# A change to a kernel

A Trainium2 kernel in raw Bass. Each change is traced through the code before it is run; then its result is given, and at the end why.

## The inputs

From the reference program:

~~~python
kernel_name = 'mk_flamingo_gated_d1_seqx_r8_f94d82'
~~~

The reference program's inputs, by name, type and shape:

~~~text
x: float32 [64, 128, 128]
ctx_1024: float32 [64, 77, 128]
g_xattn: float32 [1]
g_ffn: float32 [1]
L0_xattn_Wk: float32 [128, 128]
L0_xattn_Wq: float32 [128, 128]
L0_xattn_Wv: float32 [128, 128]
L0_ffn_sim_matrix: float32 [128, 16]
L0_ffn_gates: float32 [16]
L0_ffn_q_proj: float32 [16, 128, 128]
L0_ffn_k_proj: float32 [16, 128, 128]
L0_ffn_v_proj: float32 [16, 128, 128]
L0_ffn_o_proj: float32 [16, 128, 128]
~~~

## The kernel

This version passes the check below. Parts that the changes do not touch are left out, as marked.

~~~python
from contextlib import ExitStack
import concourse.bass as bass
from concourse import mybir
ALU = mybir.AluOpType
ACT = mybir.ActivationFunctionType
F32 = mybir.dt.float32
F16 = mybir.dt.float16
U32 = mybir.dt.uint32
I32 = mybir.dt.int32
AX_X = mybir.AxisListType.X
P = 128
G = 4
Q, K, V, O = range(4)
EPS = 1e-5
X_UP = 4096.0
W_UP = 16384.0
W_SLOTS = 4
F_SLOTS = 4
Z_SLOTS = 8
G_SLOTS = 3
LEAD = 4
O_READY = 7
Y_FIRST = 8
X_HEAD = 3
GATE_STEPS = 12
EXP_AT = 8
QUAD = 4
PAIRS_Y = 8
Y_PAIRS = ((0, 0, True), (0, 2, True), (1, 0, False), (1, 2, True),
           (2, 0, True), (2, 2, True), (3, 0, True), (3, 2, False))
Y_PAIRS_LAST = ((0, 0, True), (0, 2, False), (1, 0, True), (1, 2, False),
                (2, 0, True), (3, 0, True), (2, 2, True), (3, 2, True))
ADDS = 2 * QUAD
def flamingo_gated_moe_attention(nc, x, ctx_in, g_xattn, g_ffn, Wk, Wq, Wv, sim_matrix, gates,
                                 q_proj, k_proj, v_proj, o_proj, out):
    B, T, C = x.shape
    _, S, _ = ctx_in.shape
    E = sim_matrix.shape[1]
    assert T == P and C == P and E == 16 and B % G == 0
    NG = B // G
    N = G * P
    X_LOADS = [0, G, 2 * G, B // 4, B // 2, 3 * B // 4, B]
    RSQRT_C = float(P) ** -0.5
    PAIRS = E // 2
    with ExitStack() as ctx:
        def sb(name, shape, dt=F32):
            return ctx.enter_context(nc.sbuf_tensor(name, shape, dt))
        def psum(name):
            return ctx.enter_context(nc.psum_tensor(name, [P, N], F32))
        def sem(name):
            return ctx.enter_context(nc.semaphore(name))
        x_all = sb("x_all", [P, B, C])
        ctx_g = sb("ctx_g", [S, G, C])
        w_hi = sb("w_hi", [P, 4, E, P], F16)
        w_lo = sb("w_lo", [P, 4, E, P], F16)
        stage = sb("stage", [P, 4, E, P])
        zq = sb("zq", [P, 2, Z_SLOTS, N], F16)
# ... lines 58 to 125 left out
        blk_rows = nc.dram_tensor("blk_rows", [3, 4, 32, N], F32, kind="Internal").ap()
# ... lines 127 to 131 left out
        w_rows = nc.dram_tensor("w_rows", [NG, E * G, P], F32, kind="Internal").ap()
# ... lines 133 to 148 left out
        oT_p = psum("oT_p")
# ... lines 150 to 234 left out
        oT_hi_done = sem("oT_hi_done")
        oT_lo_done = sem("oT_lo_done")
        w_out_done = sem("w_out_done")
        y_ps = sem("y_ps")
# ... lines 239 to 242 left out
        def wait(eng, s, count):
            if count > 0:
                eng.wait_ge(s, count)
        def cap(groups):
            return min(groups, NG)
        def has(g):
            return 0 <= g < NG
        def passes(body):
            for i in range(NG + 2):
                body(i)
        def zq_at(i, s):
            g, e = (i, s + LEAD) if s < E - LEAD else (i + 1, s - E + LEAD)
            return [(g, e)] if has(g) else []
        END_Y_BANKS = ((y0, oT_p), (m0, m1), (acc[Q], acc[K]), (acc[V], x2T_p))
        def end_fill(g, p):
            return g == NG - 2 and p >= PAIRS_Y // 2
        def y_banks(g, p):
            if g == NG - 1:
                return END_Y_BANKS[p % 4]
            return END_Y_BANKS[2 + p % 2] if end_fill(g, p) else END_Y_BANKS[0]
        def y_pairs(g):
            return Y_PAIRS_LAST if g == NG - 1 else Y_PAIRS
        def y_at(i, s):
            if s % 2 == 1 or i >= NG:
                return []
            g, p = (i - 1, (s - Y_FIRST) // 2) if s >= Y_FIRST else (i - 2, (s + E - Y_FIRST) // 2)
            return [(g, p)] if has(g) else []
        def on_dve(g, p):
            return y_pairs(g)[p][2]
        def dve_pairs(g, p):
            return 6 * g + sum(pair[2] for pair in y_pairs(g)[:p])
        def pool_pairs(g, p):
            return 2 * g + sum(not pair[2] for pair in y_pairs(g)[:p])
        def wait_y_read(eng, g, p):
            if on_dve(g, p):
                wait(eng, y_added, ADDS * (dve_pairs(g, p) + 1))
            else:
                wait(eng, y_scaled, 2 * pool_pairs(g, p) + 2)
        def wait_y_summed(eng, g, p):
            b = y_pairs(g)[p][1]
            same = [n for n in range(p) if y_pairs(g)[n][1] == b and (g < NG - 1 or on_dve(g, n))]
            if not same:
                wait(eng, x1_done, g + 1)
            elif on_dve(g, same[-1]):
                wait(eng, y_added, ADDS * (dve_pairs(g, same[-1]) + 1))
            else:
                wait(eng, y_pool_added, ADDS * (pool_pairs(g, same[-1]) + 1))
        def wait_zq_low(eng, g, e):
            wait(eng, zq_lo_pool, E * g + e + 1)
        def wait_used(eng, g, e, used, last):
            if e == E - 1:
                wait(eng, last, g + 1)
            else:
                wait(eng, used, (E - 1) * g + e + 1)
        def before(g, e, slots):
            return (g, e - slots) if e >= slots else (g - 1, E + e - slots)
        def rows(t, g, b):
            return t[:, bass.ds(G * g + b, 1), :].rearrange("p a c -> p (a c)")
        def tok(b):
            return slice(b * P, (b + 1) * P)
        MAX_AT, SHARE_AT = (0, 2), ((0, 4), (0, 6))
        HIGH_AT = (0, 9)
        LOW_AT = (0, 11)
        @block.sync
        def _(sp):
# ... lines 308 to 310 left out
            def load_x(c):
                seqs = slice(X_LOADS[c], X_LOADS[c + 1])
                sp.dma_start(x_all[:, seqs, :], x_v[:, seqs, :]).then_inc(x_in[c], 16)
# ... lines 314 to 317 left out
            def load_weights(m, w):
                sp.dma_start(stage[:, m], w.rearrange("e c h -> c e h")).then_inc(proj_in[m], 16)
            def load_context(g):
                sp.wait_ge(ctxT_ps, g)
                sp.dma_start(ctx_g[:], c_v[:, bass.ds(G * g, G), :]).then_inc(ctx_loaded, 16)
            def blocks_out(n, src, done):
                sp.dma_start(blk_rows[n].rearrange("i t r -> (i t) r"),
                             src[:].rearrange("p j b n -> p (j b n)")).then_inc(done, 16)
            def blocks_in(n, dst, done):
                for j in range(4):
                    sp.dma_start(dst[32 * j:32 * (j + 1)].rearrange("t i b n -> t i (b n)"),
                                 blk_rows[n, :, :, P * j:P * (j + 1)].rearrange("i t r -> t i r")).then_inc(done, 16)
            def weight_rows(g):
                wait(sp, wT_sb, g + 1)
                sp.dma_start(w_rows[bass.ds(g, 1)].rearrange("a r n -> (a r) n"), wT[:]).then_inc(w_rows_in, 16)
                wait(sp, w_rows_in, 16 * g + 16)
            def spread(g, j, ring, done, full_done):
                wait(sp, full_done, E * g + 2 * (j - W_SLOTS + 1))
                src = w_rows[bass.ds(g, 1), 2 * G * j:2 * G * (j + 1), :].rearrange("a r n -> (a r n)")
                sp.dma_start(ring[:, j % W_SLOTS].rearrange("p e n -> p (e n)"),
                             src.partition_broadcast(P)).then_inc(done[j % W_SLOTS], 16)
            def spread_q(g, j):
                if has(g):
                    spread(g, j, wq_bc, wq_in, zq_full_done)
            def store(g):
                wait(sp, y_added, ADDS * 6 * (g + 1) + (1 if g == NG - 1 else 0))
                wait(sp, y_pool_added, ADDS * 2 * (g + 1))
                sp.dma_start(o_v[:, bass.ds(G * g, G), :], x_all[:, bass.ds(G * g, G), :]).then_inc(out_stored, 16)
# ... lines 346 to 360 left out
            def body(i):
                g1, g2, gc, gd = i + 2, i + 1, i - 1, i - 2
                for s in range(E):
                    if s in (2, 4):
# ... lines 365 to 396 left out
                    if s == 12:
                        spread_q(g2, 3)
                    if s == 11 and has(gd):
                        store(gd)
                    if s == 14:
                        spread_q(g2, 4)
# ... lines 403 to 408 left out
        def _(pool):
# ... lines 410 to 420 left out
            def setup_norms():
                pool.wait_ge(prep_dve, 3)
                nc.gpsimd.tensor_tensor(sim_nrm[:], sim_sq[:], plus_half[:], ALU.pow).then_inc(nrm_root, 1)
            def first_rstd(g):
                wait(pool, bn1_done, 2 * g + 2)
                wait(pool, xn_done, g)
                nc.gpsimd.tensor_scalar(shift1[:], mv1[:, :, 0], -1.0, None, ALU.mult)
                nc.gpsimd.tensor_scalar(rstd1[:], mv1[:, :, 1], EPS, None, ALU.add).then_inc(rstd1_step, 1)
                wait(pool, rstd1_step, 3 * g + 1)
                nc.gpsimd.tensor_tensor(rstd1[:], rstd1[:], minus_half[:], ALU.pow).then_inc(rstd1_step, 1)
                wait(pool, rstd1_step, 3 * g + 2)
                nc.gpsimd.tensor_tensor(shift1[:], shift1[:], rstd1[:], ALU.mult).then_inc(rstd1_step, 1)
            def second_rstd(g):
                wait(pool, bn2_done, 2 * g + 2)
                wait(pool, x2_done, g)
                nc.gpsimd.tensor_scalar(shift2[:], mv2[:, :, 0], -1.0, None, ALU.mult)
                nc.gpsimd.tensor_scalar(rstd2[:], mv2[:, :, 1], EPS, None, ALU.add).then_inc(rstd2_step, 1)
                wait(pool, rstd2_step, 3 * g + 1)
                nc.gpsimd.tensor_tensor(rstd2[:], rstd2[:], minus_half[:], ALU.pow).then_inc(rstd2_step, 1)
                wait(pool, rstd2_step, 3 * g + 2)
                nc.gpsimd.tensor_tensor(shift2[:], shift2[:], rstd2[:], ALU.mult).then_inc(rstd2_step, 1)
            def second_norm(g):
                wait(pool, rnorm_done, g)
                nc.gpsimd.tensor_scalar(norm2[:], mv2[:, :, 1], float(C), None, ALU.mult).then_inc(norm_step, 1)
                wait(pool, norm_step, 3 * g + 1)
                nc.gpsimd.tensor_tensor(norm2[:], norm2[:], plus_half[:, 0:G], ALU.pow).then_inc(norm_step, 1)
                wait(pool, norm_step, 3 * g + 2)
                nc.gpsimd.tensor_tensor(norm2[:], norm2[:], rstd2[:], ALU.mult).then_inc(norm_step, 1)
            def zq_low(g, e):
                wait(pool, zq_hi_done, E * g + e + 1)
                nc.gpsimd.tensor_tensor(zq[:, 1, e % Z_SLOTS, :], zq_full[:, e % F_SLOTS, :],
                                        zq[:, 0, e % Z_SLOTS, :], ALU.subtract).then_inc(zq_lo_pool, 1)
            def y_pool_add(g, p):
                k, b0, _ = y_pairs(g)[p]
                n = pool_pairs(g, p)
                wait(pool, y_scaled, 2 * n + 2)
                if g < NG - 1:
                    wait_y_summed(pool, g, p)
                for j in range(QUAD):
                    for b in range(2):
                        wait(pool, y_pool_added, ADDS * n + 2 * j + b - 1)
                        total = rows(x_all, g, b0 + b) if g < NG - 1 else y_rest[:, b, :]
                        nc.gpsimd.tensor_tensor(total, y_sc[:, n % 2, b, j, :], total,
                                                ALU.add).then_inc(y_pool_added, 1)
            def head():
                first_rstd(0)
                setup_norms()
                second_rstd(0)
                second_norm(0)
                first_rstd(1)
                for e in range(LEAD):
                    zq_low(0, e)
                first_rstd(2)
            def body(i):
                g1, g2, gc, gd = i + 2, i + 1, i - 1, i - 2
                for s in range(E):
                    if s == 0 and has(g2):
                        second_rstd(g2)
                    for g, e in zq_at(i, s):
                        zq_low(g, e)
                    if s == 1 and has(g2):
                        second_norm(g2)
                    if s == 11 and has(g1 + 1):
                        first_rstd(g1 + 1)
                    if s == 14 and has(gc) and i < NG:
                        y_pool_add(gc, 2)
                    if s == 8 and has(gd) and i <= NG:
                        y_pool_add(gd, 7)
                    if i == NG and s == 12:
                        y_pool_add(gc, 1)
                        y_pool_add(gc, 3)
            head()
            passes(body)
        @block.scalar
        def _(act):
            act.dma_start(gx[:], g_xattn.partition_broadcast(P)).then_inc(small_in, 16)
            act.dma_start(gf[:], g_ffn.partition_broadcast(P)).then_inc(small_in, 16)
            act.dma_start(gates_b[:], gates.partition_broadcast(P)).then_inc(small_in, 16)
            act.dma_start(wv_sb[:], Wv).then_inc(small_in, 16)
            act.dma_start(sim_sb[:], sim_matrix).then_inc(small_in, 16)
            def constants():
                act.wait_ge(small_in, 16 * 5)
                nc.scalar.activation(sig[:], gates_b[:], ACT.Sigmoid)
                nc.scalar.activation(tanh_x[:], gx[:], ACT.Tanh)
                nc.scalar.activation(tanh_f[:], gf[:], ACT.Tanh).then_inc(tanh_done, 1)
                act.wait_ge(tanh_done, 1)
                act.wait_ge(prep_pe, 2)
                nc.scalar.activation(wvT[:], acc[K][:, 0:P], ACT.Copy, scale=tanh_x[:]).then_inc(wvT_done, 1)
                nc.scalar.activation(exp_0[:], tanh_f[:], ACT.Exp)
            def weight_high(m):
                act.wait_ge(scales_done, 1 if m < O else 2)
                nc.scalar.activation(w_hi[:, m], stage[:, m], ACT.Copy, scale=w_up[:, m:m + 1]).then_inc(hi_done, 1)
            def zq_high(g, e):
                wait(act, zq_full_done, E * g + e + 1)
                wait_used(act, *before(g, e, Z_SLOTS), zq_used, acc_ps[V])
                nc.scalar.activation(zq[:, 0, e % Z_SLOTS, :], zq_full[:, e % F_SLOTS, :],
                                     ACT.Copy).then_inc(zq_hi_done, 1)
            def y_scale(g, p):
                k, b0, _ = y_pairs(g)[p]
                n = pool_pairs(g, p)
                wait(act, w_out_done, 2 * g + 2)
                wait(act, y_ps, PAIRS_Y * g + p + 1)
                wait(act, y_pool_added, ADDS * (n - 1))
                for b, bank in ((1, y_banks(g, p)[1]), (0, y_banks(g, p)[0])):
                    for j in range(QUAD):
                        e = QUAD * k + j
                        last = nc.scalar.activation(y_sc[:, n % 2, b, j, :], bank[:, tok(j)], ACT.Copy,
                                                    scale=w_out[:, g % 2, e, b0 + b:b0 + b + 1])
                    last.then_inc(y_scaled, 1)
            def x2_norm(g):
                wait(act, rstd2_step, 3 * g + 3)
                wait(act, x2T_ps, g)
                for b in range(G):
                    last = nc.scalar.activation(x2[:, b, :], rows(x_all, g, b), ACT.Identity,
                                                bias=shift2[:, b:b + 1], scale=rstd2[:, b:b + 1])
                last.then_inc(x2_done, 1)
            def x2T_out(g):
                wait(act, x2T_ps, g + 1)
                wait(act, x2T_moved, g)
                wait(act, logit_ps, g)
                nc.scalar.activation(x2T[:], m0[:], ACT.Copy, scale=X_UP).then_inc(x2T_sb, 1)
            def x_norm(g):
                wait(act, rstd1_step, 3 * g + 3)
                if g <= X_HEAD:
                    wait(act, xnT_ps, g)
                else:
                    wait(act, xn_blk_done, g - X_HEAD)
                for b in range(G):
                    last = nc.scalar.activation(xn[:, b, :], rows(x_all, g, b), ACT.Identity,
                                                bias=shift1[:, b:b + 1], scale=rstd1[:, b:b + 1])
                last.then_inc(xn_done, 1)
            def xnT_out(g):
                wait(act, xscore_ps, g)
                if g < X_HEAD:
                    wait(act, xnT_ps, g + 1)
                    nc.scalar.activation(xnT[:], (acc[Q] if g == 1 else m0)[:], ACT.Copy).then_inc(xnT_sb, 1)
                else:
                    wait(act, xn_mix_in, 64 * (g - X_HEAD + 1))
                    nc.scalar.activation(xnT[:].rearrange("p (b i n) -> p b i n", b=G, n=32),
                                         xn_mix[:].rearrange("p i b n -> p b i n"), ACT.Copy).then_inc(xnT_sb, 1)
            def gate_exps(g):
                wait(act, gate_arg_done, g + 1)
                nc.scalar.activation(gate_e[:], gate_arg[:], ACT.Exp).then_inc(gate_exp, 1)
            def ctxT_out(g):
                wait(act, ctxT_ps, g + 1)
                wait(act, vx_ps, g)
                nc.scalar.activation(ctxT[:], m1[:, 0:G * S], ACT.Copy).then_inc(ctxT_sb, 1)
            def kxT_out(g):
                wait(act, kxT_ps, g + 1)
                wait(act, xscore_ps, g)
                nc.scalar.activation(kxT[:], m1[:, 0:G * S], ACT.Copy, scale=RSQRT_C).then_inc(kxT_sb, 1)
            def wT_out(g):
                wait(act, wT_ps, g + 1)
                wait(act, w_rows_in, 16 * g)
                nc.scalar.activation(wT[:], m0[0:E * G, 0:P], ACT.Copy).then_inc(wT_sb, 1)
            def x_exps(g):
                wait(act, xmax_done, g + 1)
                wait(act, pxT_ps, g)
                wait(act, rsum_x_done, g)
                for b in range(G):
                    last = nc.scalar.activation(px[:, b, :], m1[:, b * S:(b + 1) * S], ACT.Exp,
                                                bias=nmax_x[:, b:b + 1],
                                                accum_out=sum_x[:, b:b + 1])
                last.then_inc(xexp_done, 1)
            def vx_out(g):
                wait(act, vx_ps, g + 1)
                wait(act, att_ps, g)
                nc.scalar.activation(vx[:], m0[0:S, :], ACT.Copy).then_inc(vx_sb, 1)
            def x2T_move(g):
                wait(act, x2T_sb, g + 1)
                wait(act, zq_full_done, E * g)
                nc.scalar.activation(x2T_p[:], x2T[:], ACT.Copy).then_inc(x2T_moved, 1)
            def pxT_out(g):
                wait(act, pxT_ps, g + 1)
                wait(act, att_ps, g)
                nc.scalar.activation(pxT[:], m1[0:S, :], ACT.Copy).then_inc(pxT_sb, 1)
            def head():
                ctxT_out(0)
                act.wait_ge(prep_pe, 1)
                nc.scalar.activation(m_kq[:], acc[Q][:, 0:P], ACT.Copy).then_inc(m_kq_done, 1)
                x_norm(0)
                kxT_out(0)
                xnT_out(0)
                constants()
                x_exps(0)
                vx_out(0)
                pxT_out(0)
                x2_norm(0)
                x2T_out(0)
                weight_high(Q)
                ctxT_out(1)
                x_norm(1)
                gate_exps(0)
                kxT_out(1)
                xnT_out(1)
                weight_high(K)
                wT_out(0)
                weight_high(V)
                x2T_move(0)
                x_exps(1)
                vx_out(1)
                pxT_out(1)
                for e in range(LEAD):
                    zq_high(0, e)
            def body(i):
                g1, g2, gc, gd = i + 2, i + 1, i - 1, i - 2
                for s in range(E):
                    if s == E - 1 and has(i):
                        wait(act, cscore_ps, i)
                        wait(act, v_blk_done, i)
                        for m, dst in enumerate((qT, kT, vT)):
                            wait(act, acc_ps[m], i + 1)
                            nc.scalar.activation(dst[:], acc[m][:], ACT.Copy,
                                                 scale=1.0 / (X_UP * W_UP)).then_inc(acc_sb[m], 1)
                    for g, e in zq_at(i, s):
                        zq_high(g, e)
                    if s == (3 if i == 0 else 0) and has(g1):
                        x_norm(g1)
                    if s == 0 and gc == NG - 1:
                        wait(act, v_tok_ps, 1)
                        wait(act, oT_ps, gc)
                        nc.scalar.activation(v_sb[:].rearrange("p b h -> p (b h)"), m0[:],
                                             ACT.Copy).then_inc(v_tok_sb, 1)
                    if s == 1 and has(g2):
                        x2_norm(g2)
                    if s == 2 and has(g2):
                        x2T_out(g2)
                    if s == 2 and has(gc):
                        wait(act, cmax_done, 2 * gc + 2)
                        wait(act, pc_blk_done, gc)
                        wait(act, rsum_c_done, gc)
                        for b in range(G):
                            last = nc.scalar.activation(pc[:, b, :], m1[:, tok(b)], ACT.Exp,
                                                        bias=nmax_c[:, b:b + 1], scale=score_scale[:],
                                                        accum_out=sum_c[:, b:b + 1])
                        last.then_inc(cexp_done, 1)
                    if s == 4 and 0 <= gc < NG - 1:
                        wait(act, v_mix_in, 64 * (gc + 1))
                        wait(act, oT_ps, gc)
                        nc.scalar.activation(v_sb[:].rearrange("p b (i n) -> p b i n", n=32),
                                             v_mix[:].rearrange("p i b n -> p b i n"), ACT.Copy).then_inc(v_tok_sb, 1)
                    if s == 4 and gc == NG - 1:
                        wait(act, cpT_ps, 1)
                        wait(act, oT_ps, gc)
                        nc.scalar.activation(pcT[:].rearrange("p i b n -> p b i n"),
                                             m1[:].rearrange("p (b i n) -> p b i n", b=G, n=32),
                                             ACT.Copy).then_inc(cpT_sb, 1)
                    if s == 5 and has(g1):
                        xnT_out(g1)
                    if s == 5 and has(g2):
                        gate_exps(g2)
                    if s == 6 and has(g1):
                        ctxT_out(g1)
                    if s == 7 and has(g1):
                        kxT_out(g1)
                    if s == Y_FIRST and has(gc):
                        wait(act, oT_ps, gc + 1)
                        wait(act, y_ps, PAIRS_Y * (gc - 1))
                        nc.scalar.activation(oT[:, gc % 2, 0, :], oT_p[:], ACT.Copy).then_inc(oT_hi_done, 1)
                    if s == 8 and has(g2):
                        wT_out(g2)
                    if s == 10 and has(g1):
                        x_exps(g1)
                    if s == 10 and has(g1):
                        vx_out(g1)
                    if s == 11 and has(g2):
                        x2T_move(g2)
                    if s == 12 and has(g1):
                        pxT_out(g1)
                    if (i, s) == HIGH_AT:
                        weight_high(O)
                    if s == 12 and has(gc) and i < NG:
                        y_scale(gc, 2)
                    if s == 6 and has(gd) and i < NG:
                        y_scale(gd, 7)
                    if i == NG and s == 9:
                        y_scale(gd, 7)
                    if i == NG and s == 12:
                        y_scale(gc, 1)
                        y_scale(gc, 3)
            head()
            passes(body)
        @block.vector
        def _(dve):
            def stats(g, src, bn, mv, done):
                for b in range(G):
                    last = nc.vector.bn_stats(bn[:, b, :], rows(src, g, b))
                last.then_inc(done, 1)
                wait(dve, done, 2 * g + 1)
                for b in range(G):
                    last = nc.vector.bn_aggr(mv[:, b, :], bn[:, b, :])
                last.then_inc(done, 1)
            def setup():
                dve.wait_ge(small_in, 16 * 5)
                nc.vector.tensor_tensor(sim_sq[:], sim_sb[:], sim_sb[:], ALU.mult).then_inc(prep_dve, 1)
                dve.wait_ge(consts, 1)
                nc.vector.tensor_copy(iota_f[:], iota_i[:]).then_inc(prep_dve, 1)
                dve.wait_ge(prep_pe, 3)
                nc.vector.tensor_copy(sim_sq[:], acc[V][:, 0:E]).then_inc(prep_dve, 1)
            def weight_max(m):
                dve.wait_ge(proj_in[m], 16)
                nc.vector.tensor_reduce(wmax[:, m:m + 1], stage[:, m].rearrange("p e h -> p (e h)"), AX_X,
                                        ALU.max, apply_absolute_value=True).then_inc(wmax_done, 1)
            def setup_gate():
                dve.wait_ge(nrm_root, 1)
                nc.vector.tensor_scalar(sim_nrm[:], sim_nrm[:], 1e-12, None, ALU.max).then_inc(sn_step, 1)
                dve.wait_ge(sn_step, 1)
                nc.vector.reciprocal(sim_nrm[:], sim_nrm[:]).then_inc(sn_step, 1)
                dve.wait_ge(sn_step, 2)
                nc.vector.tensor_tensor(sn[:], sim_sb[:], sim_nrm[:], ALU.mult).then_inc(prep_dve, 1)
            SHARE_BANKS = ((acc[V], acc[K]), (y0, oT_p))
            SHARE_STEPS = 6
            def share_largest(turn):
                dve.wait_ge(wmax_ps, 2 * turn + 1)
                nc.vector.tensor_reduce(wmax_t[:], SHARE_BANKS[turn][0][0:4, 0:P], AX_X,
                                        ALU.max).then_inc(share_step, 1)
                dve.wait_ge(share_step, SHARE_STEPS * turn + 1)
                nc.vector.tensor_scalar(wmax_d[:], ident[0:4, 0:4], wmax_t[:], None, ALU.mult).then_inc(share_step, 1)
            def weight_scales(turn):
                step = SHARE_STEPS * turn
                cols = slice(Q, O) if turn == 0 else slice(O, O + 1)
                dve.wait_ge(wmax_ps, 2 * turn + 2)
                nc.vector.tensor_scalar(wmax_all[:, cols], SHARE_BANKS[turn][1][:, cols], 2.0 ** -60, 2.0 ** 60,
                                        ALU.max, ALU.min).then_inc(share_step, 1)
                dve.wait_ge(share_step, step + 3)
                nc.vector.tensor_scalar(w_pow[:, cols].bitcast(U32), wmax_all[:, cols].bitcast(U32), 0x7F800000, None,
                                        ALU.bitwise_and).then_inc(share_step, 1)
                dve.wait_ge(share_step, step + 4)
                nc.vector.reciprocal(w_up[:, cols], w_pow[:, cols]).then_inc(share_step, 1)
                if turn == 0:
                    nc.vector.tensor_scalar(score_scale[:], w_pow[:, Q:Q + 1], w_pow[:, K:K + 1], RSQRT_C,
                                            ALU.mult, ALU.mult).then_inc(share_step, 1)
                else:
                    nc.vector.tensor_scalar(out_scale[:], w_pow[:, V:V + 1], w_pow[:, O:O + 1], 1.0 / W_UP,
                                            ALU.mult, ALU.mult).then_inc(share_step, 1)
                dve.wait_ge(share_step, step + 6)
                nc.vector.tensor_scalar(w_up[:, cols], w_up[:, cols], W_UP, None, ALU.mult).then_inc(scales_done, 1)
                if turn == 1:
                    dve.wait_ge(tanh_done, 1)
                    nc.vector.tensor_scalar(out_scale[:], out_scale[:], tanh_f[:], None, ALU.mult).then_inc(scales_done, 1)
            def weight_low(m):
                dve.wait_ge(hi_done, m + 1)
                nc.vector.scalar_tensor_tensor(
                    out=w_lo[:, m].rearrange("p e h -> p (e h)"), in0=stage[:, m].rearrange("p e h -> p (e h)"),
                    scalar=w_up[:, m:m + 1], in1=w_hi[:, m].rearrange("p e h -> p (e h)"),
                    op0=ALU.mult, op1=ALU.subtract).then_inc(lo_done, 1)
            def blocks_transposed(dst, src, done):
                nc.vector.transpose(dst[:].rearrange("p j b n -> p b j n"),
                                    src.rearrange("p b (j n) -> p b j n", n=32)).then_inc(done, 1)
            def gate_logits(g):
                def link(ins, n):
                    ins.then_inc(gate_step, 1)
                    dve.wait_ge(gate_step, GATE_STEPS * g + n)
                wait(dve, rnorm_inv, g + 1)
# ... lines 775 to 785 left out
                def link(ins, n):
                    ins.then_inc(gate_step, 1)
                    dve.wait_ge(gate_step, GATE_STEPS * g + n)
# ... lines 789 to 806 left out
            def gate_softmax(g):
                def link(ins, n):
                    ins.then_inc(gate_step, 1)
                    dve.wait_ge(gate_step, GATE_STEPS * g + n)
                wait(dve, gate_exp, g + 1)
                link(nc.vector.tensor_tensor(mask[:], gate_e[:], mask[:], ALU.mult), EXP_AT + 1)
                link(nc.vector.reduce_sum(wsum[:], mask[:], AX_X), EXP_AT + 2)
                link(nc.vector.reciprocal(wsum[:], wsum[:]), EXP_AT + 3)
                wait(dve, w_out_done, 2 * (g - G_SLOTS) + 2)
                nc.vector.tensor_tensor(w_new[:, g % G_SLOTS, 0].rearrange("p e b -> p b e"), mask[:],
                                        wsum[:].unsqueeze(2).broadcast_to([P, G, E]), ALU.mult).then_inc(w_ready, 1)
                dve.sem_inc(gate_step, 1)
            def zq_scale(g, e):
                if e == 0:
                    wait(dve, x2T_moved, g + 1)
                if e % 2 == 0:
                    j = e // 2
                    wait(dve, wq_in[j % W_SLOTS], 16 * (PAIRS // W_SLOTS * g + j // W_SLOTS + 1))
                wait_zq_low(dve, *before(g, e, F_SLOTS))
                nc.vector.tensor_tensor(zq_full[:, e % F_SLOTS, :], wq_bc[:, e // 2 % W_SLOTS, e % 2], x2T_p[:],
                                        ALU.mult).then_inc(zq_full_done, 1)
            def out_weights(g):
                dve.wait_ge(scales_done, 3)
                wait(dve, rsum_c_done, g + 1)
                nc.vector.tensor_scalar(rs_d[:], rsum_c[:], out_scale[:], None, ALU.mult).then_inc(w_out_done, 1)
                wait(dve, w_out_done, 2 * g + 1)
                wait(dve, y_added, ADDS * 6 * (g - 1))
                wait(dve, y_scaled, 4 * (g - 1))
                nc.vector.tensor_tensor(w_out[:, g % 2], w_new[:, g % G_SLOTS, 0],
                                        rs_d[:].unsqueeze(1).broadcast_to([P, E, G]), ALU.mult).then_inc(w_out_done, 1)
            def oT_low(g):
                wait(dve, oT_hi_done, g + 1)
                nc.vector.tensor_tensor(oT[:, g % 2, 1, :], oT_p[:], oT[:, g % 2, 0, :],
                                        ALU.subtract).then_inc(oT_lo_done, 1)
            def y_add(g, p):
                k, b0, _ = y_pairs(g)[p]
                n = ADDS * dve_pairs(g, p)
                wait(dve, w_out_done, 2 * g + 2)
                wait(dve, y_ps, PAIRS_Y * g + p + 1)
                wait_y_summed(dve, g, p)
                for j in range(QUAD):
                    for b, bank in enumerate(y_banks(g, p)):
                        e = QUAD * k + j
                        wait(dve, y_added, n - 1)
                        nc.vector.scalar_tensor_tensor(
                            out=rows(x_all, g, b0 + b), in0=bank[:, tok(j)],
                            scalar=w_out[:, g % 2, e, b0 + b:b0 + b + 1], in1=rows(x_all, g, b0 + b),
                            op0=ALU.mult, op1=ALU.add).then_inc(y_added, 1)
                        n += 1
            def y_rest_add():
                wait(dve, y_pool_added, ADDS * 2 * NG)
                wait(dve, y_added, ADDS * 6 * NG)
                nc.vector.tensor_tensor(x_all[:, B - 2:B, :], x_all[:, B - 2:B, :], y_rest[:],
                                        ALU.add).then_inc(y_added, 1)
            def first_stats(g):
                dve.wait_ge(x_in[max(c for c, first in enumerate(X_LOADS) if first <= g * G)], 16)
                wait(dve, rstd1_step, 3 * g)
                stats(g, x_all, bn1, mv1, bn1_done)
            def x2_norm_inverse(g):
                wait(dve, norm_step, 3 * g + 3)
                nc.vector.tensor_scalar(rnorm2[:], norm2[:], 1e-12, X_UP, ALU.max,
                                        ALU.mult).then_inc(rnorm_done, 1)
                wait(dve, rnorm_done, g + 1)
                nc.vector.reciprocal(rnorm2[:], rnorm2[:]).then_inc(rnorm_inv, 1)
            def x_max(g):
                wait(dve, xscore_ps, g + 1)
                wait(dve, xexp_done, g)
                nc.vector.tensor_reduce(nmax_x[:], m1[:, 0:G * S].rearrange("p (b t) -> p b t", b=G),
                                        AX_X, ALU.max, negate=True).then_inc(xmax_done, 1)
            def x_sum(g):
                wait(dve, xexp_done, g + 1)
                nc.vector.reciprocal(rsum_x[:], sum_x[:]).then_inc(rsum_x_done, 1)
            def x1_add(g):
                wait(dve, att_ps, g + 1)
                wait(dve, rsum_x_done, g + 1)
                for b in range(G):
                    last = nc.vector.scalar_tensor_tensor(
                        out=rows(x_all, g, b), in0=m1[:, tok(b)], scalar=rsum_x[:, b:b + 1],
                        in1=rows(x_all, g, b), op0=ALU.mult, op1=ALU.add)
                last.then_inc(x1_done, 1)
            def second_stats(g):
                wait(dve, x1_done, g + 1)
                wait(dve, rstd2_step, 3 * g)
                wait(dve, norm_step, 3 * g)
                stats(g, x_all, bn2, mv2, bn2_done)
# ... lines 892 to 921 left out
            def body(i):
                g1, g2, gc, gd = i + 2, i + 1, i - 1, i - 2
                for s in range(E):
                    for g, e in zq_at(i, s):
# ... lines 926 to 951 left out
                        blocks_transposed(pc_blk, pc[:], pc_blk_done)
                    if s == 3 and has(g2):
                        x2_norm_inverse(g2)
                    if s == 4 and has(g2):
                        gate_logits(g2)
                    if s == 5 and has(g2):
                        gate_mask(g2)
                    if s == 6 and has(g2):
                        gate_softmax(g2)
                    if s == 9 and has(g1):
                        x_max(g1)
                    if s == 10 and has(g1 + 1):
                        first_stats(g1 + 1)
                    if s == 11 and has(g1):
                        x_sum(g1)
                    if s == O_READY and has(gc) and i < NG:
                        out_weights(gc)
                    if s == Y_FIRST and has(gc):
                        oT_low(gc)
                    if s == 14 and has(g1):
                        x1_add(g1)
                    if s == 15 and has(g1):
                        second_stats(g1)
                    if (i, s) == MAX_AT:
                        weight_max(O)
                    if (i, s - 1) == SHARE_AT[0]:
                        share_largest(1)
                    if (i, s - 1) == SHARE_AT[1]:
                        weight_scales(1)
                    if (i, s) == LOW_AT:
                        weight_low(O)
                    if i == NG and s == 2:
                        y_add(gd, 4)
                    if i == NG and s == 3:
                        out_weights(gc)
                        y_add(gd, 5)
                    if i == NG and s == Y_FIRST:
                        y_add(gd, 6)
                        for p in (0, 2, 4, 5, 6, 7):
                            y_add(gc, p)
                        y_rest_add()
            head()
            passes(body)
        @block.tensor
        def _(pe):
            def setup_queries():
                pe.wait_ge(kq_in, 16 * 2)
                nc.tensor.matmul(acc[Q][:, 0:P], wk_sb[:], wq_sb[:], start=True, stop=True).then_inc(prep_pe, 1)
            def setup_values():
                pe.wait_ge(small_in, 16 * 5)
                nc.tensor.transpose(acc[K][:, 0:P], wv_sb[:], ident[:]).then_inc(prep_pe, 1)
                pe.wait_ge(prep_dve, 1)
                nc.tensor.matmul(acc[V][:, 0:E], ones[:], sim_sq[:], start=True, stop=True).then_inc(prep_pe, 1)
            def gather_max(turn, bank):
                pe.wait_ge(wmax_done, 3 + turn)
                pe.wait_ge(prep_dve, 3)
                nc.tensor.transpose(bank[0:4, 0:P], wmax[:], ident[:]).then_inc(wmax_ps, 1)
            def spread_max(turn, bank):
                pe.wait_ge(share_step, 6 * turn + 2)
                pe.wait_ge(wvT_done, 1)
                nc.tensor.matmul(bank[:, 0:4], ones[0:4, :], wmax_d[:], start=True, stop=True).then_inc(wmax_ps, 1)
            def experts(i, s):
                if i == 0 and s == 0:
                    pe.wait_ge(lo_done, 3)
                    pe.wait_ge(share_step, 3)
                    pe.wait_ge(xnT_sb, 2)
                wait_zq_low(pe, i, s)
                for m in (Q, K, V):
                    if s == 0:
                        wait(pe, acc_sb[m], i)
                    for n, (w, half) in enumerate(((w_hi, 0), (w_lo, 0), (w_hi, 1))):
                        last = nc.tensor.matmul(acc[m][:], w[:, m, s, :], zq[:, half, s % Z_SLOTS, :],
                                                start=(s == 0 and n == 0), stop=(s == E - 1 and n == 2))
                        if (m, n) in SMALL_AT:
                            small_product(i, s, SMALL_AT.index((m, n)))
                    if s == E - 1:
                        last.then_inc(acc_ps[m], 1)
                if s < E - 1:
                    last.then_inc(zq_used, 1)
            def y_chunk(g, k, b, bank):
                for n, (half, w) in enumerate(((0, w_hi), (0, w_lo), (1, w_hi))):
                    last = nc.tensor.matmul(bank[:], oT[:, g % 2, half, tok(b)],
                                            w[:, O, QUAD * k:QUAD * (k + 1), :].rearrange("p e c -> p (e c)"),
                                            start=(n == 0), stop=(n == 2))
                return last
            def y_pair(g, p):
                if p == 0:
                    if g == 0:
                        pe.wait_ge(lo_done, 4)
                    pe.wait_ge(oT_hi_done, g + 1)
                    pe.wait_ge(oT_lo_done, g + 1)
                if g == NG - 1:
                    if p == 0:
                        wait_y_read(pe, NG - 2, 3)
                    elif p < 4:
                        wait_y_read(pe, NG - 2, p + 4)
                    else:
                        wait_y_read(pe, g, p - 4)
                elif not end_fill(g, p):
                    if p > 0:
                        wait_y_read(pe, g, p - 1)
                    elif g > 0:
                        wait_y_read(pe, g - 1, PAIRS_Y - 1)
                elif p < 6:
                    for m in ((Q, K), (V,))[p % 2]:
                        wait(pe, acc_sb[m], NG)
                    wait(pe, zq_full_done, E * NG)
                else:
                    wait_y_read(pe, g, p - 2)
                k, b0, _ = y_pairs(g)[p]
                for b, bank in enumerate(y_banks(g, p)):
                    last = y_chunk(g, k, b0 + b, bank)
                last.then_inc(y_ps, 1)
            SMALL_AT = [(Q, 1), (K, 0), (K, 2), (V, 1)]
            def small_product(i, s, b):
                g1, g2 = i + 2, i + 1
                if s == 4 and has(g2):
                    if b == 0:
                        wait(pe, x2T_sb, g2 + 1)
                    last = nc.tensor.matmul(m0[:, b * E:(b + 1) * E], x2T[:, tok(b)], sn[:],
                                            start=True, stop=True)
                    if b == G - 1:
                        last.then_inc(logit_ps, 1)
                if s == 9 and has(g1):
                    if b == 0:
                        wait(pe, xnT_sb, g1 + 1)
                        wait(pe, kxT_sb, g1 + 1)
                    last = nc.tensor.matmul(m1[:, b * S:(b + 1) * S], xnT[:, tok(b)],
                                            kxT[:, b * S:(b + 1) * S], start=True, stop=True)
                    if b == G - 1:
                        last.then_inc(xscore_ps, 1)
            def scores(g, i):
                wait(pe, acc_sb[K], g + 1)
                wait(pe, x1_done, cap(i + 2))
                for b in range(G):
                    done = nc.tensor.matmul(m1[:, tok(b)], qT[:, tok(b)], kT[:, tok(b)], start=True, stop=True)
                done.then_inc(cscore_ps, 1)
            def x2_transpose(g):
                wait(pe, x2_done, g + 1)
                wait(pe, vx_sb, g + 1)
                for b in range(G):
                    last = nc.tensor.transpose(m0[:, tok(b)], x2[:, b, :], ident[:])
                last.then_inc(x2T_ps, 1)
            def xn_transpose(g):
                wait(pe, xn_done, g + 1)
                wait(pe, logit_read, cap(g))
                for b in range(G):
                    last = nc.tensor.transpose((acc[Q] if g == 1 else m0)[:, tok(b)], xn[:, b, :], ident[:])
                last.then_inc(xnT_ps, 1)
            def ctx_transpose(g):
                wait(pe, ctx_loaded, 16 * g + 16)
                wait(pe, cexp_done, cap(g - 2))
                wait(pe, x1_done, cap(g))
                for b in range(G):
                    last = nc.tensor.transpose(m1[:, b * S:(b + 1) * S], ctx_g[:, b, :],
                                               ident[0:S, 0:S])
                last.then_inc(ctxT_ps, 1)
            def kx_product(g):
                wait(pe, ctxT_sb, g + 1)
                nc.tensor.matmul(m1[:, 0:G * S], m_kq[:], ctxT[:], start=True, stop=True).then_inc(kxT_ps, 1)
            def w_transpose(g):
                wait(pe, w_ready, g + 1)
                if g == X_HEAD - 2:
                    wait(pe, xnT_sb, X_HEAD)
                nc.tensor.transpose(m0[:, 0:P], w_new[:, g % G_SLOTS].rearrange("p h e b -> p (h e b)"),
                                    ident[:]).then_inc(wT_ps, 1)
            def vx_product(g):
                wait(pe, wT_sb, cap(g))
                wait(pe, xnT_sb, g + 1)
                for b in range(G):
                    last = nc.tensor.matmul(m0[0:S, tok(b)], ctxT[:, b * S:(b + 1) * S], wvT[:],
                                            start=True, stop=True)
                last.then_inc(vx_ps, 1)
            def px_transpose(g):
                wait(pe, xexp_done, g + 1)
                for b in range(G):
                    last = nc.tensor.transpose(m1[0:S, tok(b)], px[:, b, :], ident[:])
                last.then_inc(pxT_ps, 1)
            def att_product(g):
                wait(pe, pxT_sb, g + 1)
                wait(pe, vx_sb, g + 1)
                for b in range(G):
                    last = nc.tensor.matmul(m1[:, tok(b)], pxT[:, tok(b)], vx[:, tok(b)],
                                            start=True, stop=True)
                last.then_inc(att_ps, 1)
            def head():
                pe.wait_ge(consts, 1)
                ctx_transpose(0)
                setup_queries()
                setup_values()
                pe.wait_ge(m_kq_done, 1)
# ... lines 1143 to 1165 left out
            def body(i):
                g1, g2, gc, gd = i + 2, i + 1, i - 1, i - 2
                for s in range(E):
                    if has(i):
# ... lines 1170 to 1179 left out
                    if end and s < 2:
                        y_pair(gd, PAIRS_Y // 2 + s)
                    if s == 1 and has(gc) and not end:
                        scores(gc, i)
# ... lines 1184 to 1196 left out
                    if s == O_READY and has(gc):
                        wait(pe, v_tok_sb, gc + 1)
                        if end:
                            wait(pe, cpT_sb, 1)
                        else:
                            wait(pe, cpT_in, 64 * (gc + 1))
                        if end:
                            wait_y_read(pe, gd, 3)
                        elif gc > 0:
                            wait(pe, y_scaled, 2 * pool_pairs(gd, PAIRS_Y - 1) + 1)
                        for b in range(G):
                            last = nc.tensor.matmul(oT_p[:, tok(b)], v_sb[:, b, :], pcT[:, :, b, :],
                                                    start=True, stop=True)
                        last.then_inc(oT_ps, 1)
                    if end and s in (8, 9):
                        y_pair(gd, PAIRS_Y - 10 + s)
                    if end and s == 12:
                        for p in range(PAIRS_Y):
# ... lines 1215 to 1231 left out
_INS = ['x', 'ctx_1024', 'g_xattn', 'g_ffn', 'L0_xattn_Wk', 'L0_xattn_Wq', 'L0_xattn_Wv', 'L0_ffn_sim_matrix',
        'L0_ffn_gates', 'L0_ffn_q_proj', 'L0_ffn_k_proj', 'L0_ffn_v_proj', 'L0_ffn_o_proj']
def kernel(**inputs):
# ... lines 1235 to 1237 left out
    from concourse.bass_utils import run_bass_kernel_spmd as _run
    nc = _bacc.Bacc("TRN2", target_bir_lowering=False, num_devices=1)
    arrays, args = {}, []
    for name in _INS:
        a = _np.ascontiguousarray(inputs[name])
        arrays[f"in_{name}_dram"] = a
        args.append(nc.dram_tensor(f"in_{name}_dram", a.shape, _mybir.dt.from_np(a.dtype), kind="ExternalInput").ap())
    out = nc.dram_tensor("out_dram", arrays["in_x_dram"].shape, _mybir.dt.float32, kind="ExternalOutput").ap()
# ... lines 1246 to 1249 left out
~~~

## The check

Each version is built for the chip and then run in the instruction-level simulator with its race detector on. The run must end, and the outputs must be finite and agree with the reference within bounds. A version can fail by a data race, a semaphore race, a deadlock, NaN or inf, wrong values, a read of memory that it has not written, or a refusal by the build. The simulator fills memory that was never written with NaN and refuses most reads of bytes that still belong to an earlier tile. The race detector takes semaphore waits and drains, with what follows from them, as order. Queue order serves between TensorE's matmuls and transposes, except in the row-tile case below; on another engine it does not order a compute instruction's write after an earlier compute instruction's read, whatever the distance. It also counts as data races, when nothing orders them, two engines on one PSUM bank and 32-partition quadrant, reads included; two matmuls from different row tiles of one tiling mode into one bank and quadrant; and two Pool instructions in which different Q7 cores both read or both write the same 16 partitions, the cores being counted from each operand's start partition. A wait on an engine's compute instruction covers its earlier compute instructions. Most reads of SBUF or PSUM bytes last written under another tensor's name are refused, padding included.

## Change 1, to the kernel above

~~~diff
--- before.py
+++ after.py
@@ -515,13 +515,14 @@
                 wait_used(act, *before(g, e, Z_SLOTS), zq_used, acc_ps[V])
                 nc.scalar.activation(zq[:, 0, e % Z_SLOTS, :], zq_full[:, e % F_SLOTS, :],
                                      ACT.Copy).then_inc(zq_hi_done, 1)
-            def y_scale(g, p):
+            def y_scale(g, p, banks=(1, 0)):
                 k, b0, _ = y_pairs(g)[p]
                 n = pool_pairs(g, p)
                 wait(act, w_out_done, 2 * g + 2)
                 wait(act, y_ps, PAIRS_Y * g + p + 1)
                 wait(act, y_pool_added, ADDS * (n - 1))
-                for b, bank in ((1, y_banks(g, p)[1]), (0, y_banks(g, p)[0])):
+                for b in banks:
+                    bank = y_banks(g, p)[b]
                     for j in range(QUAD):
                         e = QUAD * k + j
                         last = nc.scalar.activation(y_sc[:, n % 2, b, j, :], bank[:, tok(j)], ACT.Copy,
@@ -632,8 +633,14 @@
                             wait(act, acc_ps[m], i + 1)
                             nc.scalar.activation(dst[:], acc[m][:], ACT.Copy,
                                                  scale=1.0 / (X_UP * W_UP)).then_inc(acc_sb[m], 1)
+                    if s == 6 and has(g1):
+                        ctxT_out(g1)
+                    if s == 6 and has(gd) and i < NG:
+                        y_scale(gd, 7, banks=(1,))
                     for g, e in zq_at(i, s):
                         zq_high(g, e)
+                    if s == 6 and has(gd) and i < NG:
+                        y_scale(gd, 7, banks=(0,))
                     if s == (3 if i == 0 else 0) and has(g1):
                         x_norm(g1)
                     if s == 0 and gc == NG - 1:
@@ -669,8 +676,6 @@
                         xnT_out(g1)
                     if s == 5 and has(g2):
                         gate_exps(g2)
-                    if s == 6 and has(g1):
-                        ctxT_out(g1)
                     if s == 7 and has(g1):
                         kxT_out(g1)
                     if s == Y_FIRST and has(gc):
@@ -691,8 +696,6 @@
                         weight_high(O)
                     if s == 12 and has(gc) and i < NG:
                         y_scale(gc, 2)
-                    if s == 6 and has(gd) and i < NG:
-                        y_scale(gd, 7)
                     if i == NG and s == 9:
                         y_scale(gd, 7)
                     if i == NG and s == 12:
@@ -1028,8 +1031,9 @@
                         last.then_inc(acc_ps[m], 1)
                 if s < E - 1:
                     last.then_inc(zq_used, 1)
-            def y_chunk(g, k, b, bank):
-                for n, (half, w) in enumerate(((0, w_hi), (0, w_lo), (1, w_hi))):
+            def y_chunk(g, k, b, bank, terms=(0, 1, 2)):
+                for n in terms:
+                    half, w = ((0, w_hi), (0, w_lo), (1, w_hi))[n]
                     last = nc.tensor.matmul(bank[:], oT[:, g % 2, half, tok(b)],
                                             w[:, O, QUAD * k:QUAD * (k + 1), :].rearrange("p e c -> p (e c)"),
                                             start=(n == 0), stop=(n == 2))
@@ -1039,7 +1043,6 @@
                     if g == 0:
                         pe.wait_ge(lo_done, 4)
                     pe.wait_ge(oT_hi_done, g + 1)
-                    pe.wait_ge(oT_lo_done, g + 1)
                 if g == NG - 1:
                     if p == 0:
                         wait_y_read(pe, NG - 2, 3)
@@ -1059,8 +1062,15 @@
                 else:
                     wait_y_read(pe, g, p - 2)
                 k, b0, _ = y_pairs(g)[p]
-                for b, bank in enumerate(y_banks(g, p)):
-                    last = y_chunk(g, k, b0 + b, bank)
+                if p == 0:
+                    for b, bank in enumerate(y_banks(g, p)):
+                        y_chunk(g, k, b0 + b, bank, terms=(0, 1))
+                    pe.wait_ge(oT_lo_done, g + 1)
+                    for b, bank in enumerate(y_banks(g, p)):
+                        last = y_chunk(g, k, b0 + b, bank, terms=(2,))
+                else:
+                    for b, bank in enumerate(y_banks(g, p)):
+                        last = y_chunk(g, k, b0 + b, bank)
                 last.then_inc(y_ps, 1)
             SMALL_AT = [(Q, 1), (K, 0), (K, 2), (V, 1)]
             def small_product(i, s, b):
~~~

### Trace

1. The diff, hunk by hunk.
 - Hunk 1: `y_scale` gains `banks=(1, 0)`. It touches `y_sc`, `w_out`, the y banks and `y_scaled`.
 - Hunk 2: in the Scalar `body`, at s == 6, `ctxT_out(g1)` moves ahead of `zq_high`. `y_scale(gd, 7)` is split, bank 1 before `zq_high` and bank 0 after it.
 - Hunks 3 and 4: the old places of those calls are removed.
 - Hunk 5: `y_chunk` gains `terms`.
 - Hunk 6: the wait on `oT_lo_done` leaves the head of `y_pair`.
 - Hunk 7: for p == 0 the order is hi and lo weights on both banks, then the wait, then term 2 on both.

2. The split of `y_scale`. The default `(1, 0)` with `bank = y_banks(g, p)[b]` gives the old pairs. Each bank's loop ends in `last.then_inc(y_scaled, 1)`, so one call with `(1,)` and one with `(0,)` still make two increments, bank 1 first. Both calls repeat the same three waits, which are monotone thresholds.
 For gd = 0, n = `pool_pairs(0, 7)`: Y_PAIRS has False at p = 2 and p = 7, so n = 1. The thresholds are `w_out_done` 2, `y_ps` 8 and `y_pool_added` 0. Values after the halves are 3 and 4; the Pool waits for `2 * n + 2` = 4. Every consumer keeps its count.

3. Who uses the first increment alone? The tensor queue at s == O_READY waits `y_scaled` at `2 * pool_pairs(gd, 7) + 1` = 3 for gd = 0, then writes `oT_p`. `y_banks` outside the end is `(y0, oT_p)`, so bank 1 is `oT_p`, read first. The order holds. For g = NG-2, p = 7 `end_fill` gives other banks, but that call is the one at i == NG and uses the default; i < NG gives gd at most NG-3.
 `y0` is written next by pair p = 0 of gc, which waits `wait_y_read(pe, g - 1, 7)`: `2 * 1 + 2` = 4, both halves. This closes the bank accesses.

4. Does the new Scalar order deadlock? At i = 2, s = 6 the Scalar queue now does `ctxT_out(4)`, then half of `y_scale(0, 7)`, then `zq_high` for (2, 10), then the other half.
 `y_at(i, s)` gives for odd s below 8 the pair `(i - 2, (s + 8) // 2)`: s = 1 → 4, 3 → 5, 5 → 6, 7 → 7. Pair 7 is therefore listed for s = 7; where in the tensor step it is issued lies in the left-out part of `body`. The question is whether pair 7 needs `zq_high(2, 10)`. The tensor queue runs experts(i, 5), experts(i, 6) and perhaps experts(i, 7) before pair 7. `experts(i, 7)` needs `wait_zq_low(pe, i, 7)`, and zq (i, 7) was made at s = 3 with LEAD 4. At s = 6 the Scalar has finished zq up to (i, 9), from s = 5. So even with `experts(i, 7)` first, nothing before pair 7 needs (i, 10).

5. The other needs of pair 7. It waits `wait_y_read(pe, gd, 6)`: p = 6 is on DVE, so `y_added` reaches `ADDS * (dve_pairs + 1)`. The DVE add of pair 6 stands at an unprinted place, apart from the i == NG calls. If that add came after `zq_scale` for a later s, does `zq_scale` need the Scalar? `zq_scale(i, e)` waits `wait_zq_low` for e - 4, via Pool from `zq_high(i, e - 4)`. With the Scalar held before `zq_high(i, 10)`, zq_full up to (i, 12) can still be made, that is DVE steps s = 6 to 8. The DVE at step s = 8 would stop in `oT_low(gc)`, which waits `oT_hi_done`. Pair 6 belongs to slot s = 5 of the tensor queue, so its add is plausibly listed at DVE s = 5 to 7; the printed `y_at` fits that, though the call is left out.
 The ring spread for weights waits on `zq_full_done`, also within the same bound.

6. The reverse question: does the tensor queue reach pair 7 while held by something the Scalar does later in s = 6 or s = 7? Small products at s == 4 need `x2T_sb` (Scalar s = 2), and those at s == 9 come later. `kx_product` needs `ctxT_sb`, which is now earlier. Old code called `y_scale(gd, 7)` at the end of s = 6, after `zq_high(i, 10)` and with `kxT_out` at s = 7 still ahead. So pair 7 never depended on `kxT_out`. The new dependency is only `zq_high(i, 10)` waiting for bank 1, and step 4 finds no printed path back from (i, 10) to pair 7, since the tensor needs (i, 10) only at `experts(i, 10)`.

7. `ctxT_out(g1)` ahead of `zq_high`. It waits `ctxT_ps` and `vx_ps` at g, then reads `m1` and writes `ctxT`. `ctx_transpose(g)` waits `ctx_loaded`, `cexp_done` at `cap(g - 2)` and `x1_done` at `cap(g)`. With g = i + 2, `cexp_done` i is reached by gc = i - 1 at Scalar s = 2, earlier. `x1_done` i + 2 comes from `x1_add(i + 1)` at DVE s = 14 of pass i - 1. `ctxT` readers of the previous group are the kx and vx products; the vx wait is in the function and kx precedes vx on the tensor queue. No wait is lost by the move, because both waits are inside the function.
 At s = 6 nothing between the old and new places touches `m1`: x_norm, x2 and exps calls belong to other s.

8. Slot reuse by `y_sc`. The wait `y_pool_added, ADDS * (n - 1)` guards slot n % 2 for the whole call, and it stands in both halves. Between halves, `zq_high` writes other tensors. `w_out[:, g % 2]` of gd is rewritten by `out_weights` for g + 2, which waits `y_scaled` at `4 * (g - 1)` with that g, so all halves of the earlier group count.

9. The p = 0 reorder. Term 0 of bank 0 has start=True, term 1 accumulates; bank 1 likewise; then term 2 on each with stop=True. The banks are two distinct full 2 KiB banks (`[P, N]` F32, N = 512), so each start clears only its own bits, as the Trainium skill's PSUM page states. Nothing else enters those banks between.
 But bank 1 is `oT_p` when g < NG - 1, and for g = NG - 1 p = 0 uses END_Y_BANKS[0], also `(y0, oT_p)`. `oT_p` holds the group's attention output, read by the Scalar copy (`oT_hi_done`) and by DVE's `oT_low`: `nc.vector.tensor_tensor(oT[:, g % 2, 1, :], oT_p[:], oT[:, g % 2, 0, :], ...)`, signalled by `oT_lo_done`.

10. Does any wait now stand between that DVE read and term 0 of bank 1? At p = 0: `lo_done`, `oT_hi_done` g + 1, then the bank wait of the previous group (`y_scaled` or `y_added` of g - 1), then term 0 into `y0`, term 1, then term 0 into `oT_p`. The `oT_lo_done` wait follows. `oT_low(g)` starts after the same `oT_hi_done`, so the start=True matmul into `oT_p` runs beside the DVE read. For g = 0 no bank wait exists at all. `wait_y_read(g - 1, 7)` covers Scalar work of the earlier group, not this DVE read. Scalar queue work after `oT_hi_done` does not cover it either.
 Only two 512-column matmuls on `y0` lie before, and they are no semaphore order. The write and the read share one bank and all four quadrants, with the matmul overwriting data that `oT_low` still needs.

11. Weighing. The splits in hunks 1 to 4 close by the counts in steps 2 and 3. The fault met first is at the first group, p = 0: unordered PSUM access on `oT_p`, certain on every schedule because the wait was the only ordering. It would also corrupt the low half, but the race detector should report before any comparison. A data race is the forecast.

Verdict before the run: it fails with a data race (chance of passing: 4 in 100).

### Result

The version failed with a data race.

~~~text
PsumBankConflict: PSUM bank conflict (core 0): PE WRITE(oT_p) and the earlier DVE READ(oT_p) both use PSUM bank 5, partitions 0-31, and nothing orders them: the earlier instruction is DVE instruction #213 and engine PE is only synchronized with DVE instructions through #212.
Prior Instruction I-4889 : DVE TensorTensor wait:S[oT_hi_done]>=1 out=[dt.float16@oT_set+512:[[2048, 128], [1, 512]]] in=[dt.float32@oT_p_set:[[512, 128], [1, 512]], dt.float16@oT_set:[[2048, 128], [1, 512]]] op=AluOpType.subtract  update:S[oT_lo_done]++1
Current Instruction I-9097 :  PE Matmult out=[dt.float32@oT_p_set:[[512, 128], [1, 512]]] in=[dt.float16@w_hi_set+6144:[[8192, 128], [1, 512]], dt.float16@oT_set+128:[[2048, 128], [1, 128]]] start_tensor_calc=True stop_tensor_calc=False tile_size=(128, 128) tile_position=(0, 0) 
~~~

## Trying a fix

Step 10 found it: matmul I-9097, the start=True term 0 into `oT_p`, bank 5, is unordered after `oT_low(0)`, DVE #213. Only `oT_p` conflicts; `y0` may start early. The repair must place the `oT_lo_done` wait before bank 1's first term.

~~~diff
--- before.py
+++ after.py
@@ -1065,6 +1065,7 @@
                 if p == 0:
                     for b, bank in enumerate(y_banks(g, p)):
+                        if b == 1:
+                            pe.wait_ge(oT_lo_done, g + 1)
                         y_chunk(g, k, b0 + b, bank, terms=(0, 1))
-                    pe.wait_ge(oT_lo_done, g + 1)
                     for b, bank in enumerate(y_banks(g, p)):
                         last = y_chunk(g, k, b0 + b, bank, terms=(2,))
~~~

Every write to `oT_p` and every read of the low half now follows the wait, while both early terms on `y0` keep their head start; `y0`'s earlier readers stay ordered by `lo_done` or `wait_y_read`. Semaphore counts do not move, and `oT_low` needs nothing from the waiting matmuls. The remaining risk is the moved Scalar work, first split at i == 2 and partly dependent on unprinted placements, but its counts and slot margins close. Chance of passing: 89 in 100.

The patched version passed the check.

The run confirms the order at `oT_p` and the rest of the change under the simulator; the patched version was not run on a chip. The patch cures the fault and gives up only the early start of `oT_p`'s terms 0 and 1. The forecast's "Every write to `oT_p`" holds for the group's `y_chunk` writes: the attention product writes `oT_p` earlier. Hunks 1 to 4 were not tested alone, and their order rests partly on left-out lines.

## Why change 1 failed

Before the change, `pe.wait_ge(oT_lo_done, g + 1)` at the head of `y_pair` stood before every matmul of p == 0, and so kept those into `oT_p` after `oT_low`'s read of it; `oT_hi_done` covers only the Scalar copy.

The checker's bank rule decides the case. On a chip nothing orders the two: the PSUM page says hardware does not arbitrate, an overlap raises `PSUM_COLLISION` and readers mostly get wrong data; a matmul that lands first overwrites what `oT_low` needs. Whether they overlap in time was not run on a chip.

The trace in hindsight. The forecast was right, and steps 9 and 10 decided it. Step 11's "certain on every schedule" holds for the missing order. Step 10's "runs beside the DVE read" and step 11's "It would also corrupt the low half" claim too much, because the overlap or overwriting depends on timing. Step 4 misreads `y_at`: `if s % 2 == 1 or i >= NG` returns an empty list for odd s, so pairs 4 to 7 are listed at s = 0, 2, 4 and 6, and step 5's slot "s = 5" for pair 6 should be s = 4. Pair 7 is then listed earlier than step 4 assumed, so its bound is not weakened. Step 6's "only" leaves out that `zq_high(i, 10)` now also waits behind `ctxT_out(g1)`. Steps 4 to 6 rested on left-out tensor and DVE lines, step 5 on a guess ("plausibly listed"). The patched version keeps the split `y_scale` and the earlier `ctxT_out`, so those doubts are settled for the simulator. No second fault showed.

To carry over. When a wait is moved later past writes so that work can start early, list every buffer those writes touch and check whether the awaited instruction, or an earlier one that the wait covers, reads or writes one of them with no other order to the moved work: here `oT_lo_done` guarded the reuse of `oT_p` as well as the low half of `oT`.
